# A change to a kernel

A Trainium2 kernel in raw Bass. Each change is traced through the code before it is run; then its result is given, and at the end why.

## The inputs

The reference program's inputs, by name, type and shape:

~~~text
x: float32 [16, 128, 1024]
ctx_4096: float32 [16, 128, 1024]
L0_xattn_Wq: float32 [1024, 1024]
L0_xattn_Wk: float32 [1024, 256]
L0_xattn_Wv: float32 [1024, 256]
L0_xattn_Wo: float32 [1024, 1024]
L0_ffn_w_gate: float32 [512, 1024]
L0_ffn_s_wgate: float32 [512]
L0_ffn_w_up: float32 [512, 1024]
L0_ffn_s_wup: float32 [512]
L0_ffn_w_down: float32 [1024, 512]
L0_ffn_s_wdown: float32 [1024]
L0_ffn_inv_gate: float32 [1024]
L0_ffn_inv_up: float32 [1024]
L0_ffn_inv_inter: float32 [512]
~~~

## The kernel

This version passes the check below. Parts that the changes do not touch are left out, as marked.

~~~python
from contextlib import ExitStack
import concourse.bass as bass
from concourse import mybir
F32 = mybir.dt.float32
F16 = mybir.dt.float16
BF16 = mybir.dt.bfloat16
ALU = mybir.AluOpType
ACT = mybir.ActivationFunctionType
AX_X = mybir.AxisListType.X
P = 128
NB = 16
PAIRS = NB // 2
D = 1024
KC = D // P
HD = 32
NKV = 8
REP = 4
NT = 2
KVD = NKV * HD
FF = 512
FC = FF // P
SPLIT = 3 * HD
WSCALE = 64.0
UNSCALE = 1.0 / WSCALE
SM_SCALE = float(HD) ** -0.5
EPS = 1e-5
QMAX = 127.0
# ... lines 28 to 33 stand in the diff
S1_HI = {n: i for i, n in enumerate(["k0", "k1", "x00", "x01", "x10", "x11", "q0", "q1", "q2", "q3"])}
NH1 = len(S1_HI)
S3 = {n: i for i, n in enumerate(
    ["wo00", "wo01", "wo10", "wo11"] +
    [f"{n}{b}" for b in range(2) for n in ("tg", "gate", "tu", "up", "ti", "dna", "dnb")])}
def build(nc, x, ctx_t, wq, wk, wv, wo, w_gate, w_up, w_down,
          s_wgate, s_wup, s_wdown, inv_gate, inv_up, inv_inter, out):
    with ExitStack() as stack:
        def sb(name, shape, dt):
# ... lines 43 to 49 stand in the diff
        wgu_sb = [sb(f"w_{n}", [P, KC, FF], F16) for n in ("gate", "up")]
        wd_sb = sb("w_down_sb", [P, FC, D], F16)
        inv_sb = [sb(f"inv_{n}", [P, D], F32) for n in ("gate", "up")]
        invi_sb = sb("inv_inter_sb", [P, FF], F32)
        sgu_sb = [sb(f"s_{n}", [P, FF], F32) for n in ("gate", "up")]
        sd_sb = sb("s_down", [P, D], F32)
        ident32 = sb("ident32", [P, P], F32)
        ident16 = sb("ident16", [P, P], F16)
        ones32 = sb("ones32", [P, HD], F32)
        minus_half = sb("minus_half", [P, 1], F32)
        inp = [sb(f"inp{b}", [P, D], F32) for b in range(2)]
        act_t = {h: sb(f"act_t_{h}", [P, KC, 2, P], F16) for h in ("hi", "lo")}
        k_st = {h: sb(f"k_st_{h}", [P, 2, NT, P], F16) for h in ("hi", "lo")}
        q_st = {h: sb(f"q_st_{h}", [P, 2, NT, REP * P], F16) for h in ("hi", "lo")}
# ... lines 64 to 68 left out
        k_stack = sb("k_stack", [P, 4, NT, P], F16)
        q_stack = sb("q_stack", [P, 4, NT, REP * P], F16)
        v_cur = sb("v_cur", [P, KVD], F32)
        neg_max = sb("neg_max", [P, NKV * REP], F16)
        probs = sb("probs", [P, 4, REP * P], F32)
        o_norm = sb("o_norm", [P, REP * P], F32)
        o_t = {h: sb(f"o_t_{h}", [P, 2, NT, REP, P], F16) for h in ("hi", "lo")}
        x2 = [sb(f"x2_{b}", [P, D], F32) for b in range(2)]
        xb = sb("xb", [P, D], BF16)
        xs = sb("xs", [P, D], F32)
        code_g = sb("code_g", [P, D], F16)
        codes = [code_g, xb.ap().bitcast(F16) if hasattr(xb, "ap") else xb[:, :].bitcast(F16)]
        q_t = sb("q_t", [P, KC, P], F16)
        g_buf = sb("g_buf", [P, FF], F32)
        u_buf = sb("u_buf", [P, FF], F32)
        t_buf = sb("t_buf", [P, FF], F32)
        inter = sb("inter", [P, FF], BF16)
# ... lines 86 to 89 left out
        amax = sb("amax", [P, 3], F32)
        scale = sb("scale", [P, 3], F32)
        rscale = sb("rscale", [P, 3], F32)
        bank1 = [stack.enter_context(nc.psum_tensor(f"bank1_{i}", [P, 512], F32)) for i in range(2)]
        bank_s = [stack.enter_context(nc.psum_tensor(f"bank_s{i}", [P, 512], F32)) for i in range(2)]
        bank_o = stack.enter_context(nc.psum_tensor("bank_o", [P, 512], F32))
        bank_d = stack.enter_context(nc.psum_tensor("bank_d", [P, 512], F32))
        bank3 = [stack.enter_context(nc.psum_tensor(f"bank3_{i}", [P, 512], F32)) for i in range(2)]
# ... lines 98 to 109 stand in the diff
        ctx_hi = sem("ctx_hi")
        ctx_split = sem("ctx_split")
        s1_full = sem("s1_full")
        s1_hi = sem("s1_hi")
        s1_free = sem("s1_free")
        ln1_part = sem("ln1_part")
        ln1_var = sem("ln1_var")
        ln1_eps = sem("ln1_eps")
# ... lines 118 to 140 left out
        rounded = sem("rounded")
        code_ready = sem("code_ready")
        tq_full = sem("tq_full")
# ... lines 144 to 148 left out
        inter_ready = sem("inter_ready")
        xi_ready = sem("xi_ready")
        rounded_i = sem("rounded_i")
        code_i_ready = sem("code_i_ready")
# ... lines 153 to 156 left out
        def needed(value):
            return not isinstance(value, int) or value > 0
        def passed(eng, p):
            if not isinstance(p, int):
                eng.sem_inc(waits_passed, 1)
        def is_first(p):
            return isinstance(p, int) and p == 0
        def of_pair(step):
            return lambda p, *args: None if p is None else step(p, *args)
        def iterations(eng, iteration):
            iteration(0, None, None)
            iteration(1, 0, None)
            iteration(2, 1, 0)
            with eng.Fori(2, PAIRS - 1) as i:
                iteration(i + 1, i, i - 1)
            iteration(None, PAIRS - 1, PAIRS - 2)
            iteration(None, None, PAIRS - 1)
# ... lines 174 to 201 stand in the diff
                    sp.wait_ge(s1_full, N1 * (p - 1) + S1[f"x{b}1"] + 1)
                    passed(sp, p)
                sp.dma_start(inp[b][:, :], ctx_t[2 * p + b]).then_inc(ctx_loaded[b], 16)
            @of_pair
            def load_x(p, b):
                sp.wait_ge(ctx_split, 2 * p + b + 1)
                passed(sp, p)
                sp.dma_start(inp[b][:, :], x[2 * p + b]).then_inc(x_loaded[b], 16)
            @of_pair
            def load_res(p, b):
                if needed(16 * p):
# ... lines 213 to 222 stand in the diff
                r = 2 * p + b
                sp.wait_ge(s1_free, N1 * p + S1["k1"] + 1)
                passed(sp, p)
                if needed(8 * r):
                    sp.wait_ge(st_full, 8 * r)
                    passed(sp, p)
                for g in range(4):
                    rows = slice(HD * g, HD * g + HD)
                    for i, h in enumerate(("hi", "hi", "lo")):
                        sp.dma_start(k_stack[HD * i:HD * i + HD, g, :, :], k_st[h][rows, b, :, :]).then_inc(k_stacked, 16)
            @of_pair
            def fill_v(p, b):
                sp.wait_ge(s1_free, N1 * p + S1["v1"] + 1)
                passed(sp, p)
                if needed(2 * (2 * p + b)):
                    sp.wait_ge(pv_full, 2 * (2 * p + b))
                    passed(sp, p)
                sp.dma_start(v_cur[:, :], v_st[:, b, :]).then_inc(v_stacked, 16)
            @of_pair
            def fill_q(p, b):
                sp.wait_ge(s1_free, N1 * p + S1["q3"] + 1)
                passed(sp, p)
                for g in range(4):
# ... lines 246 to 269 stand in the diff
                fill_q(cur, 0)
                load_res(prv, 0)
                load_res(prv, 1)
                if not is_first(nxt):
                    load_ctx(nxt, 0)
                    load_ctx(nxt, 1)
                fill_k(cur, 1)
                fill_v(cur, 1)
                fill_q(cur, 1)
                if not is_first(nxt):
                    load_x(nxt, 0)
                    load_x(nxt, 1)
            iterations(sp, iteration)
            for b in range(2):
                sp.wait_ge(stored[b], 16 * PAIRS)
        @block.tensor
        def _(pe):
            def bank_of(p, name):
                n = S1[name]
                if needed(N1 * p + n - 1):
                    pe.wait_ge(s1_free, N1 * p + n - 1)
                return bank1[n % 2]
            @of_pair
            def k(p, c, part):
                bank = bank1[S1[f"k{c}"] % 2]
                if part == 0:
# ... lines 296 to 302 stand in the diff
                                               act_t[m][:, kc, :, :].rearrange("p b n -> p (b n)"),
                                               start=(kc == 0 and (a, m) == PARTS[0]),
                                               stop=(kc == KC - 1 and (a, m) == PARTS[-1]))
                if part == 1:
                    ins.then_inc(s1_full, 1)
            @of_pair
# ... lines 309 to 315 stand in the diff
                                               start=(kc == 0 and (a, m) == PARTS[0]),
                                               stop=(kc == KC - 1 and (a, m) == PARTS[-1]))
                ins.then_inc(s1_full, 1)
            @of_pair
            def xt(p, b, half):
                bank = bank_of(p, f"x{b}{half}")
                pe.wait_ge(xn_ready, 2 * p + b + 1)
                for c in range(4):
                    kc = 4 * half + c
                    ins = nc.tensor.transpose(bank[:, c * P:(c + 1) * P], inp[b][:, kc * P:(kc + 1) * P], ident32[:, :])
                ins.then_inc(s1_full, 1)
            @of_pair
            def q(p, item, part):
                bank = bank1[S1[f"q{item}"] % 2][:, :].rearrange("p (b j n) -> p b j n", b=2, j=2)
                if part == 0:
# ... lines 331 to 342 stand in the diff
                    ins.then_inc(s1_full, 1)
            @of_pair
            def s(p, b, g):
                r = 2 * p + b
                if g == 0:
                    pe.wait_ge(k_stacked, 192 * (r + 1))
                    pe.wait_ge(q_stacked, 192 * (r + 1))
                if g < 2:
                    if needed(8 * r - 1 + g):
                        pe.wait_ge(exp_done, 8 * r - 1 + g)
                else:
                    if needed(8 * r + g - 1):
                        pe.wait_ge(max_done, 8 * r + g - 1)
                for j in range(REP):
                    ins = nc.tensor.matmul(bank_s[g % 2][:, j * P:(j + 1) * P],
                                           q_stack[0:SPLIT, g % 4, g // 4, j * P:(j + 1) * P],
                                           k_stack[0:SPLIT, g % 4, g // 4, :], start=True, stop=True)
                ins.then_inc(s_full, 1)
            @of_pair
            def st(p, b, g):
# ... lines 363 to 365 left out
                if g >= 2:
                    if needed(8 * r + g - 1):
# ... lines 368 to 370 left out
                for j in range(REP):
                    h = REP * g + j
                    ins = nc.tensor.matmul(bank_s[g % 2][:, j * P:(j + 1) * P],
                                           neg_max[:, h:h + 1].broadcast_to([P, P]), ident16[:, :],
                                           start=False, stop=(j == REP - 1), skip_group_check=True)
                ins.then_inc(st_full, 1)
            @of_pair
            def pv(p, b, t):
                r = 2 * p + b
                pe.wait_ge(v_stacked, 16 * (r + 1))
                if needed(2 * r + t):
                    pe.wait_ge(norm_done, 2 * r + t)
                pe.wait_ge(exp_done, 8 * r + 4 * t + 4)
                for g in range(4):
                    rows = slice(HD * g, HD * g + HD)
                    nc.tensor.matmul(bank_o[rows, :], v_cur[:, (4 * t + g) * HD:(4 * t + g + 1) * HD],
                                     probs[:, g, :], start=True, stop=True, tile_position=(0, HD * g))
                for g in range(4):
                    rows = slice(HD * g, HD * g + HD)
                    ins = nc.tensor.matmul(bank_d[rows, :], ones32[:, :], probs[:, g, :],
                                           start=True, stop=True, tile_position=(0, HD * g))
                ins.then_inc(pv_full, 1)
            @of_pair
            def wo_(p, b, n, c0, c1):
                r = 2 * p + b
                idx = S3[f"wo{b}{n}"]
                if c0 == 0:
                    pe.wait_ge(o_split, 2 * r + 2)
                    if b == 0:
                        if needed(4 * p - 1 + n):
                            pe.wait_ge(dn_scaled, 4 * p - 1 + n)
                    else:
# ... lines 403 to 409 stand in the diff
                                               wo_sb[m][:, c, n * 512:(n + 1) * 512],
                                               start=(c == 0 and (a, m) == PARTS[0]),
                                               stop=(c == KC - 1 and (a, m) == PARTS[-1]))
                if c1 == KC:
                    ins.then_inc(wo_full, 1)
            @of_pair
            def tq(p, b, side):
                r = 2 * p + b
                u = "gu".index(side)
                bank = bank3[S3[f"t{side}{b}"] % 2][:, :].bitcast(F16)
                pe.wait_ge(code_ready, 2 * r + u + 1)
# ... lines 421 to 426 left out
                for kc in range(KC):
                    ins = nc.tensor.transpose(bank[:, kc * P:(kc + 1) * P], codes[u][:, kc * P:(kc + 1) * P], ident16[:, :])
                ins.then_inc(tq_full, 1)
            @of_pair
            def gu(p, b, name):
                r = 2 * p + b
                u = ("gate", "up").index(name)
                bank = bank3[S3[f"{name}{b}"] % 2]
                pe.wait_ge(qt_ready, 3 * r + u + 1)
                if u == 1:
                    pe.wait_ge(gu_scaled, 2 * r + 1)
                elif b == 0:
                    pe.wait_ge(resid, 4 * p + 4)
# ... lines 440 to 446 stand in the diff
                ins.then_inc(gu_full, 1)
            @of_pair
            def ti(p, b):
                r = 2 * p + b
                bank = bank3[S3[f"ti{b}"] % 2][:, :].bitcast(F16)
                pe.wait_ge(code_i_ready, r + 1)
                pe.wait_ge(qt_ready, 3 * r + 2)
                for c in range(FC):
                    ins = nc.tensor.transpose(bank[:, c * P:(c + 1) * P], inter[:, c * P:(c + 1) * P].bitcast(F16), ident16[:, :])
                ins.then_inc(tq_full, 1)
            @of_pair
            def dn(p, b, n):
                r = 2 * p + b
                bank = bank3[S3[f"dn{'ab'[n]}{b}"] % 2]
# ... lines 461 to 466 stand in the diff
                ins.then_inc(dn_full, 1)
            pe.wait_ge(consts_ready, 4)
            def iteration(nxt, cur, prv):
                wo_(prv, 0, 0, 0, 8)
                wo_(prv, 0, 1, 0, 8)
                wo_(prv, 1, 0, 0, 8)
                for g in range(8):
                    wo_(prv, 1, 1, g, g + 1)
# ... lines 475 to 515 left out
        def s1_target(tiles, name):
            bank = bank1[S1[name] % 2]
            if name[0] == "k":
                return tiles["k"][:, :, int(name[1]), :], bank[:, 0:2 * P].rearrange("p (b n) -> p b n", b=2)
            if name[0] == "x":
                b, half = int(name[1]), int(name[2])
                return tiles["x"][:, 4 * half:4 * half + 4, b, :], bank[:, :].rearrange("p (c n) -> p c n", c=4)
            item = int(name[1])
            t, jp = item // 2, item % 2
            return tiles["q"][:, :, t, jp * 256:(jp + 1) * 256], bank[:, :].rearrange("p (b n) -> p b n", b=2)
        hi_tiles = {"k": k_st["hi"], "x": act_t["hi"], "q": q_st["hi"]}
        lo_tiles = {"k": k_st["lo"], "x": act_t["lo"], "q": q_st["lo"]}
        @block.scalar
        def _(act):
            @of_pair
            def hi(p, name):
                dst, src = s1_target(hi_tiles, name)
                act.wait_ge(s1_full, N1 * p + S1[name] + 1)
                if name[0] == "k":
                    if needed(192 * 2 * p):
                        act.wait_ge(k_stacked, 192 * 2 * p)
                if name[0] == "q":
                    if needed(192 * 2 * p):
                        act.wait_ge(q_stacked, 192 * 2 * p)
                nc.scalar.activation(dst, src, ACT.Copy, scale=1.0 if name[0] == "x" else UNSCALE).then_inc(s1_hi, 1)
# ... lines 541 to 546 stand in the diff
                act.wait_ge(st_full, 8 * r + g + 1)
                nc.scalar.activation(probs[:, g % 4, :], bank_s[g % 2][:, :], ACT.Exp, scale=SM_SCALE).then_inc(exp_done, 1)
            @of_pair
            def o_hi_(p, b, t):
                r = 2 * p + b
                act.wait_ge(norm_done, 2 * r + t + 1)
                if needed(2 * r - 2):
                    act.wait_ge(wo_full, 2 * r - 2)
                nc.scalar.copy(o_t["hi"][:, b, t, :, :].rearrange("p j n -> p (j n)"), o_norm[:, :]).then_inc(o_hi, 1)
            @of_pair
            def qt(p, b, u):
                r = 2 * p + b
                name = ("tg", "tu", "ti")[u]
                n = (KC, KC, FC)[u]
                bank = bank3[S3[f"{name}{b}"] % 2][:, :].bitcast(F16)
                act.wait_ge(tq_full, 3 * r + u + 1)
                if u == 0:
                    if needed(2 * r):
                        act.wait_ge(dn_full, 2 * r)
                else:
                    if needed(2 * r + u):
                        act.wait_ge(gu_full, 2 * r + u)
                nc.scalar.copy(q_t[:, 0:n, :].rearrange("p c n -> p (c n)"), bank[:, 0:n * P]).then_inc(qt_ready, 1)
            @of_pair
            def tanh(p, b):
                r = 2 * p + b
                act.wait_ge(gu_scaled, 2 * r + 1)
# ... lines 574 to 614 stand in the diff
                exp(cur, 1, 5)
                exp(cur, 1, 6)
                hi(nxt, "q3")
                exp(cur, 1, 7)
                o_hi_(cur, 1, 1)
            iterations(act, iteration)
        @block.vector
        def _(dve):
            @of_pair
            def lo(p, name):
                dst, src = s1_target(lo_tiles, name)
                high, _ = s1_target(hi_tiles, name)
                dve.wait_ge(s1_hi, NH1 * p + S1_HI[name] + 1)
                nc.vector.scalar_tensor_tensor(dst, src, 1.0 if name[0] == "x" else UNSCALE, high,
                                               ALU.mult, ALU.subtract).then_inc(s1_free, 1)
            @of_pair
            def v(p, b):
                dve.wait_ge(s1_full, N1 * p + S1[f"v{b}"] + 1)
                if needed(16 * 2 * p):
                    dve.wait_ge(v_stacked, 16 * 2 * p)
                nc.vector.tensor_scalar(v_st[:, b, :], bank1[S1[f"v{b}"] % 2][:, 0:KVD], UNSCALE, None,
                                        ALU.mult).then_inc(s1_free, 1)
            def stats(src, st_, mv, veps, part, var, r, b):
                for h in range(2):
                    nc.vector.bn_stats(st_[:, b, h, :], src[:, h * 512:(h + 1) * 512]).then_inc(part, 1)
                dve.wait_ge(part, 3 * r + 2)
                passed(dve, r)
# ... lines 642 to 645 left out
            def ln1_stats(p, b):
                r = 2 * p + b
                dve.wait_ge(x_loaded[b], 16 * (p + 1))
                stats(inp[b], st1, mv1, veps1, ln1_part, ln1_var, r, b)
            @of_pair
            def ln1_apply(p, b):
                r = 2 * p + b
                dve.wait_ge(ln1_rstd, r + 1)
                nc.vector.tensor_scalar(inp[b][:, :], inp[b][:, :], mv1[:, b, 0:1], rstd1[:, b:b + 1],
                                        ALU.subtract, ALU.mult).then_inc(xn_ready, 1)
            @of_pair
            def max_(p, b, g):
                r = 2 * p + b
                if g == 0:
                    if needed(8 * r):
                        dve.wait_ge(st_full, 8 * r)
                dve.wait_ge(s_full, 8 * r + g + 1)
                nc.vector.tensor_reduce(neg_max[:, REP * g:REP * g + REP],
                                        bank_s[g % 2][:, :].rearrange("p (j n) -> p j n", j=REP),
                                        AX_X, ALU.max, negate=True).then_inc(max_done, 1)
            @of_pair
            def norm(p, b, t):
                r = 2 * p + b
                dve.wait_ge(pv_full, 2 * r + t + 1)
                if needed(2 * r + t):
# ... lines 671 to 673 left out
                nc.vector.tensor_tensor(o_norm[:, :], bank_o[:, :], o_norm[:, :], ALU.mult).then_inc(norm_done, 1)
            @of_pair
            def resid_(p, b, n):
# ... lines 677 to 681 left out
                nc.vector.scalar_tensor_tensor(x2[b][:, cols], bank3[S3[f"wo{b}{n}"] % 2][:, :], UNSCALE, x2[b][:, cols],
                                               ALU.mult, ALU.add).then_inc(resid, 1)
            @of_pair
            def ln2_stats(p, b):
                r = 2 * p + b
                dve.wait_ge(resid, 2 * r + 2)
                stats(x2[b], st2, mv2, veps2, ln2_part, ln2_var, r, b)
            @of_pair
            def ln2_apply(p, b):
                r = 2 * p + b
                dve.wait_ge(ln2_rstd, r + 1)
                if needed(3 * r - 1):
                    dve.wait_ge(tq_full, 3 * r - 1)
                nc.vector.tensor_scalar(xb[:, :], x2[b][:, :], mv2[:, b, 0:1], rstd2[:, b:b + 1],
                                        ALU.subtract, ALU.mult).then_inc(xb_ready, 1)
            def dynamic_scale(src, r, u):
                nc.vector.tensor_reduce(amax[:, u:u + 1], src, AX_X, ALU.max,
                                        apply_absolute_value=True).then_inc(amax_step, 1)
                dve.wait_ge(amax_step, 9 * r + 3 * u + 1)
                nc.vector.tensor_scalar(scale[:, u:u + 1], amax[:, u:u + 1], 1.0 / QMAX, 1e-8,
                                        ALU.mult, ALU.max).then_inc(amax_step, 1)
                dve.wait_ge(amax_step, 9 * r + 3 * u + 2)
                nc.vector.reciprocal(rscale[:, u:u + 1], scale[:, u:u + 1]).then_inc(amax_step, 1)
                dve.wait_ge(amax_step, 9 * r + 3 * u + 3)
            @of_pair
            def quant(p, b, u):
                r = 2 * p + b
                dve.wait_ge(xs_ready, 2 * r + u + 1)
                dynamic_scale(xs[:, :], r, u)
                nc.vector.tensor_scalar(xs[:, :], xs[:, :], rscale[:, u:u + 1], ROUND, ALU.mult, ALU.add).then_inc(rounded, 1)
            @of_pair
            def gscale(p, b, u):
                r = 2 * p + b
                dve.wait_ge(gu_full, 2 * r + u + 1)
                if needed(2 * r - 1 + u):
# ... lines 717 to 722 stand in the diff
            def swiglu(p, b):
                r = 2 * p + b
                dve.wait_ge(tanh_done, r + 1)
                nc.vector.scalar_tensor_tensor(g_buf[:, :], t_buf[:, :], 1.0, g_buf[:, :],
                                               ALU.add, ALU.mult).then_inc(swiglu_step, 1)
                dve.wait_ge(swiglu_step, 2 * r + 1)
                dve.wait_ge(gu_scaled, 2 * r + 2)
                nc.vector.scalar_tensor_tensor(u_buf[:, :], g_buf[:, :], 0.5, u_buf[:, :],
                                               ALU.mult, ALU.mult).then_inc(swiglu_step, 1)
                dve.wait_ge(swiglu_step, 2 * r + 2)
                if needed(3 * r):
                    dve.wait_ge(tq_full, 3 * r)
                nc.vector.tensor_scalar(inter[:, :], u_buf[:, :], LIMIT, -LIMIT, ALU.min, ALU.max).then_inc(inter_ready, 1)
# ... lines 736 to 741 stand in the diff
            @of_pair
            def dn(p, b, n):
                r = 2 * p + b
                dve.wait_ge(dn_full, 2 * r + n + 1)
                if n == 0:
                    dve.wait_ge(inter_ready, r + 1)
# ... lines 748 to 758 stand in the diff
                ln2_apply(prv, 0)
                resid_(prv, 1, 0)
                max_(cur, 0, 0)
                max_(cur, 0, 1)
                quant(prv, 0, 0)
                max_(cur, 0, 2)
                max_(cur, 0, 3)
                max_(cur, 0, 4)
                quant(prv, 0, 1)
                max_(cur, 0, 5)
                max_(cur, 0, 6)
                max_(cur, 0, 7)
                resid_(prv, 1, 1)
                ln2_stats(prv, 1)
                ln2_apply(prv, 1)
                gscale(prv, 0, 0)
                gscale(prv, 0, 1)
                swiglu(prv, 0)
# ... lines 777 to 782 stand in the diff
                v(nxt, 1)
                ln1_stats(nxt, 0)
                ln1_apply(nxt, 0)
                ln1_stats(nxt, 1)
                ln1_apply(nxt, 1)
                quant(prv, 1, 0)
                dn(prv, 0, 0)
                dn(prv, 0, 1)
                lo(nxt, "x00")
# ... lines 792 to 797 stand in the diff
                swiglu(prv, 1)
                max_(cur, 1, 0)
                max_(cur, 1, 1)
# ... lines 801 to 813 stand in the diff
                lo(nxt, "q3")
                norm(cur, 1, 1)
            iterations(dve, iteration)
        @block.gpsimd
        def _(pool):
# ... lines 819 to 830 stand in the diff
            def rstd(veps, dst, var, done, r, b):
                pool.wait_ge(var, r + 1)
                nc.gpsimd.tensor_tensor(dst[:, b:b + 1], veps[:, b:b + 1], minus_half[:, :], ALU.pow).then_inc(done, 1)
            @of_pair
            def rstd1_(p, b):
                rstd(veps1, rstd1, ln1_var, ln1_rstd, 2 * p + b, b)
            @of_pair
            def rstd2_(p, b):
                rstd(veps2, rstd2, ln2_var, ln2_rstd, 2 * p + b, b)
            @of_pair
# ... lines 841 to 858 stand in the diff
                pool.wait_ge(o_hi, 2 * r + t + 1)
# ... lines 860 to 876 stand in the diff
                for n in range(2):
                    cols = slice(n * 512, (n + 1) * 512)
                    pool.wait_ge(dn_scaled, 2 * r + n + 1)
                    nc.gpsimd.tensor_tensor(x2[b][:, cols], x2[b][:, cols], (g_buf, u_buf)[n][:, :],
                                            ALU.add).then_inc(fin_half, 1)
                pool.wait_ge(fin_half, 2 * r + 2)
                pool.dma_start(out[2 * p + b], x2[b][:, :]).then_inc(stored[b], 16)
            nc.gpsimd.memset(ident32[:, :], 0.0).then_inc(consts_ready, 1)
            nc.gpsimd.memset(ones32[:, :], 1.0).then_inc(consts_ready, 1)
            pool.wait_ge(consts_ready, 2)
            nc.gpsimd.affine_select(out=ident32[:, :], in_=ident32[:, :], compare_op=ALU.not_equal, fill=1.0,
                                    base=0, pattern=[[-1, P]], channel_multiplier=1).then_inc(consts_ready, 1)
# ... lines 889 to 934 stand in the diff
            iterations(pool, iteration)
def kernel(**inputs):
    import numpy as np
    import concourse.bacc as bacc
    from concourse.bass_utils import run_bass_kernel_spmd
    a = {k: np.asarray(v) for k, v in inputs.items()}
    def on_partitions(w):
        k, n = w.shape
        return w.reshape(k // P, P, n).transpose(1, 0, 2).reshape(P, -1)
    wq = a["L0_xattn_Wq"].reshape(D, NT, 4, REP, HD).transpose(0, 1, 3, 2, 4).reshape(D, D)
    wo = a["L0_xattn_Wo"].reshape(NT, 4, REP, HD, D).transpose(0, 2, 1, 3, 4).reshape(D, D)
# ... lines 946 to 952 stand in the diff
        "s_wgate": a["L0_ffn_s_wgate"], "s_wup": a["L0_ffn_s_wup"], "s_wdown": a["L0_ffn_s_wdown"],
        "inv_gate": a["L0_ffn_inv_gate"], "inv_up": a["L0_ffn_inv_up"], "inv_inter": a["L0_ffn_inv_inter"],
    }
    nc = bacc.Bacc("TRN2", target_bir_lowering=False, num_devices=1)
    given, args = {}, []
    for name, value in arrays.items():
        value = np.ascontiguousarray(value)
        given[f"in_{name}"] = value
        args.append(nc.dram_tensor(f"in_{name}", value.shape, mybir.dt.from_np(value.dtype), kind="ExternalInput").ap())
# ... lines 962 to 965 left out
~~~

## The check

Each version is built for the chip and then run in the instruction-level simulator with its race detector on. The run must end, and the outputs must be finite and agree with the reference within bounds. A version can fail by a data race, a semaphore race, a deadlock, NaN or inf, wrong values, a read of memory that it has not written, or a refusal by the build. The simulator fills memory that was never written with NaN and refuses most reads of bytes that still belong to an earlier tile.

## Change 1, to the kernel above

~~~diff
--- before.py
+++ after.py
@@ -28,6 +28,7 @@
 LIMIT = 10.0
 ROUND = 12582912.0
 PIECE = 1024
+SLOTS = 5
 PARTS = (("hi", "hi"), ("hi", "lo"), ("lo", "hi"))
 S1 = {n: i for i, n in enumerate(["k0", "k1", "v0", "v1", "x00", "x01", "x10", "x11", "q0", "q1", "q2", "q3"])}
 N1 = len(S1)
@@ -43,7 +44,7 @@
             return stack.enter_context(nc.sbuf_tensor(name, shape, dt))
         def sem(name):
             return stack.enter_context(nc.semaphore(name))
-        wq_sb = {h: sb(f"wq_{h}", [P, KC, 2 * REP, P], F16) for h in ("hi", "lo")}
+        wq_sb = {h: sb(f"wq_{h}", [P, 2 * REP, KC, P], F16) for h in ("hi", "lo")}
         wk_sb = {h: sb(f"wk_{h}", [P, KC, NT, P], F16) for h in ("hi", "lo")}
         wv_sb = {h: sb(f"wv_{h}", [P, KC, KVD], F16) for h in ("hi", "lo")}
         wo_sb = {h: sb(f"wo_{h}", [P, 2 * REP, D], F16) for h in ("hi", "lo")}
@@ -98,12 +99,9 @@
         waits_passed = sem("waits_passed")
         consts_ready = sem("consts_ready")
         rows_loaded = sem("rows_loaded")
-        wa_loaded = [sem(f"wa_loaded{i}") for i in range(3)]
-        wb_loaded = [sem(f"wb_loaded{i}") for i in range(2)]
-        wa_hi = sem("wa_hi")
-        wa_lo = sem("wa_lo")
-        wb_hi = sem("wb_hi")
-        wb_done = sem("wb_done")
+        w_loaded = [sem(f"w_loaded{i}") for i in range(SLOTS)]
+        w_hi = sem("w_hi")
+        w_lo = sem("w_lo")
         ctx_loaded = [sem(f"ctx_loaded{b}") for b in range(2)]
         x_loaded = [sem(f"x_loaded{b}") for b in range(2)]
         res_loaded = [sem(f"res_loaded{b}") for b in range(2)]
@@ -174,28 +172,29 @@
         def pieces(dram, dst, n):
             return [(dram[:, c * PIECE:(c + 1) * PIECE], {h: v[:, c * PIECE:(c + 1) * PIECE] for h, v in dst.items()})
                     for c in range(n)]
-        split_a = (pieces(wk, {h: v[:, :, :, :].rearrange("p a b c -> p (a b c)") for h, v in wk_sb.items()}, 2)
-                   + pieces(wv, {h: v[:, :, :].rearrange("p a b -> p (a b)") for h, v in wv_sb.items()}, 2)
-                   + pieces(wq, {h: v[:, :, :, :].rearrange("p a b c -> p (a b c)") for h, v in wq_sb.items()}, 8))
-        split_b = (pieces(wo, {h: v[:, :, :].rearrange("p a b -> p (a b)") for h, v in wo_sb.items()}, 8)
-                   + pieces(w_gate, {"hi": wgu_sb[0][:, :, :].rearrange("p a b -> p (a b)")}, 4)
-                   + pieces(w_up, {"hi": wgu_sb[1][:, :, :].rearrange("p a b -> p (a b)")}, 4)
-                   + pieces(w_down, {"hi": wd_sb[:, :, :].rearrange("p a b -> p (a b)")}, 4))
-        probs_flat = probs[:, :, :].rearrange("p a b -> p (a b)")
-        slot_a = [probs_flat[:, 0:PIECE], probs_flat[:, PIECE:2 * PIECE], x2[0][:, :]]
-        slot_b = [x2[1][:, :], xs[:, :]]
-        NA, NBP = len(split_a), len(split_b)
+        def flat(t):
+            return t[:, :, :].rearrange("p a b -> p (a b)") if len(t.shape) == 3 else t[:, :, :, :].rearrange("p a b c -> p (a b c)")
+        split = [(dram, {h: flat(v) for h, v in dst.items()}, n) for dram, dst, n in
+                 ((wk, wk_sb, 2), (wv, wv_sb, 2), (wq, wq_sb, 8), (wo, wo_sb, 8))]
+        whole = [(w_gate, {"hi": flat(wgu_sb[0])}, 4), (w_up, {"hi": flat(wgu_sb[1])}, 4), (w_down, {"hi": flat(wd_sb)}, 4)]
+        weights = [piece for w in split + whole for piece in pieces(*w)]
+        W_K, W_V, W_Q, W_O, W_GATE, W_UP, W_DOWN = 0, 2, 4, 12, 20, 24, 28
+        NW, NSPLIT = len(weights), W_GATE
+        slots = [x2[0][:, :], x2[1][:, :], xs[:, :], flat(probs)[:, 0:PIECE], flat(probs)[:, PIECE:2 * PIECE]]
+        slot_of, uses = [], []
+        for n in range(NW):
+            slot_of.append(n % SLOTS if n < W_O else (n - W_O) % 3)
+            uses.append(slot_of[:n + 1].count(slot_of[n]))
         block = stack.enter_context(nc.Block())
         @block.sync
         def _(sp):
-            def load_a(n):
-                if needed(n - 3 + 1):
-                    sp.wait_ge(wa_lo, n - 3 + 1)
-                sp.dma_start(slot_a[n % 3], split_a[n][0]).then_inc(wa_loaded[n % 3], 16)
-            def load_b(n):
-                if needed(n - 2 + 1):
-                    sp.wait_ge(wb_done, n - 2 + 1)
-                sp.dma_start(slot_b[n % 2], split_b[n][0]).then_inc(wb_loaded[n % 2], 16)
+            def load_piece(n):
+                earlier = [m for m in range(n) if slot_of[m] == slot_of[n]]
+                if earlier and earlier[-1] < NSPLIT:
+                    sp.wait_ge(w_lo, earlier[-1] + 1)
+                if earlier and earlier[-1] >= NSPLIT:
+                    sp.wait_ge(w_hi, earlier[-1] + 1)
+                sp.dma_start(slots[slot_of[n]], weights[n][0]).then_inc(w_loaded[slot_of[n]], 16)
             @of_pair
             def load_ctx(p, b):
                 if needed(N1 * (p - 1) + S1[f"x{b}1"] + 1):
@@ -213,10 +212,7 @@
                     sp.wait_ge(stored[b], 16 * p)
                     passed(sp, p)
                 if is_first(p):
-                    sp.wait_ge(wa_lo, NA)
-                    passed(sp, p)
-                    sp.wait_ge(wb_done, NBP)
-                    passed(sp, p)
+                    sp.wait_ge(w_hi, NW)
                 sp.dma_start(x2[b][:, :], x[2 * p + b]).then_inc(res_loaded[b], 16)
             @of_pair
             def fill_k(p, b):
@@ -246,24 +242,21 @@
                     rows = slice(HD * g, HD * g + HD)
                     for i, h in enumerate(("hi", "lo", "hi")):
                         sp.dma_start(q_stack[HD * i:HD * i + HD, g, :, :], q_st[h][rows, b, :, :]).then_inc(q_stacked, 16)
-            for n in range(2):
-                load_a(n)
             load_ctx(0, 0)
-            load_a(2)
+            load_piece(0)
             load_ctx(0, 1)
-            for n in range(3, NA):
-                load_a(n)
-                if n == 6:
-                    load_b(0)
-                    load_b(1)
+            for n in range(1, 6):
+                load_piece(n)
             load_x(0, 0)
             load_x(0, 1)
+            for n in range(6, 20):
+                load_piece(n)
             rows = [(inv_sb[0], inv_gate), (inv_sb[1], inv_up), (invi_sb, inv_inter),
                     (sgu_sb[0], s_wgate), (sgu_sb[1], s_wup), (sd_sb, s_wdown)]
-            for n in range(2, NBP):
-                load_b(n)
             for dst, src in rows:
                 sp.dma_start(dst[:, :], src.partition_broadcast(P)).then_inc(rows_loaded, 16)
+            for n in range(20, NW):
+                load_piece(n)
             def iteration(nxt, cur, prv):
                 fill_k(cur, 0)
                 fill_v(cur, 0)
@@ -296,7 +289,7 @@
                     bank_of(p, f"k{c}")
                     pe.wait_ge(ctx_split, 2 * p + 2)
                     if is_first(p):
-                        pe.wait_ge(wa_lo, 2)
+                        pe.wait_ge(w_lo, W_V)
                 for kc in range(4 * part, 4 * part + 4):
                     for a, m in PARTS:
                         ins = nc.tensor.matmul(bank[:, 0:2 * P], wk_sb[a][:, kc, c, :],
@@ -309,7 +302,7 @@
             def v(p, b):
                 bank = bank_of(p, f"v{b}")
                 if is_first(p):
-                    pe.wait_ge(wa_lo, 4)
+                    pe.wait_ge(w_lo, W_Q)
                 for kc in range(KC):
                     for a, m in PARTS:
                         ins = nc.tensor.matmul(bank[:, 0:KVD], act_t[a][:, kc, b, :], wv_sb[m][:, kc, :],
@@ -331,12 +324,12 @@
                     bank_of(p, f"q{item}")
                     if item == 0:
                         pe.wait_ge(s1_free, N1 * p + S1["x11"] + 1)
-                        if is_first(p):
-                            pe.wait_ge(wa_lo, NA)
+                    if is_first(p):
+                        pe.wait_ge(w_lo, W_Q + 2 * (item + 1))
                 jj = part // 2
                 for kc in range(4 * (part % 2), 4 * (part % 2) + 4):
                     for a, m in PARTS:
-                        ins = nc.tensor.matmul(bank[:, :, jj, :], wq_sb[a][:, kc, 2 * item + jj, :], act_t[m][:, kc, :, :],
+                        ins = nc.tensor.matmul(bank[:, :, jj, :], wq_sb[a][:, 2 * item + jj, kc, :], act_t[m][:, kc, :, :],
                                                start=(kc == 0 and (a, m) == PARTS[0]),
                                                stop=(kc == KC - 1 and (a, m) == PARTS[-1]))
                 if part == 3:
@@ -403,7 +396,7 @@
                         if needed(4 * p + 1 + n):
                             pe.wait_ge(resid, 4 * p + 1 + n)
                     if is_first(p):
-                        pe.wait_ge(wb_done, 8)
+                        pe.wait_ge(w_lo, W_GATE)
                 for c in range(c0, c1):
                     for a, m in PARTS:
                         ins = nc.tensor.matmul(bank3[idx % 2][:, :], o_t[a][:, b, c // REP, c % REP, :],
@@ -440,7 +433,7 @@
                 else:
                     pe.wait_ge(dn_scaled, 4 * p + 2)
                 if is_first(p):
-                    pe.wait_ge(wb_done, NBP)
+                    pe.wait_ge(w_hi, (W_UP, W_DOWN)[u])
                 for kc in range(KC):
                     ins = nc.tensor.matmul(bank[:, :], q_t[:, kc, :], wgu_sb[u][:, kc, :],
                                            start=(kc == 0), stop=(kc == KC - 1))
@@ -461,6 +454,8 @@
                 pe.wait_ge(qt_ready, 3 * r + 3)
                 if n == 0:
                     pe.wait_ge(gu_scaled, 2 * r + 2)
+                if is_first(p):
+                    pe.wait_ge(w_hi, NW)
                 for c in range(FC):
                     ins = nc.tensor.matmul(bank[:, :], q_t[:, c, :], wd_sb[:, c, n * 512:(n + 1) * 512],
                                            start=(c == 0), stop=(c == FC - 1))
@@ -541,6 +536,8 @@
             @of_pair
             def exp(p, b, g):
                 r = 2 * p + b
+                if g == 0 and is_first(r):
+                    act.wait_ge(w_lo, W_O)
                 if g % 4 == 0:
                     if needed(2 * r + g // 4):
                         act.wait_ge(pv_full, 2 * r + g // 4)
@@ -574,41 +571,79 @@
                 if needed(r):
                     act.wait_ge(code_i_ready, r)
                 nc.scalar.activation(t_buf[:, :], g_buf[:, :], ACT.Tanh, scale=0.5).then_inc(tanh_done, 1)
-            for n, (_, dst) in enumerate(split_a):
-                act.wait_ge(wa_loaded[n % 3], 16 * (n // 3 + 1))
-                nc.scalar.activation(dst["hi"], slot_a[n % 3], ACT.Copy, scale=WSCALE).then_inc(wa_hi, 1)
-            act.wait_ge(wa_lo, NA)
+            @of_pair
+            def ctx_hi_(p, b):
+                act.wait_ge(ctx_loaded[b], 16 * (p + 1))
+                if needed(N1 * p):
+                    act.wait_ge(s1_full, N1 * p)
+                src = inp[b][:, :].rearrange("p (c n) -> p c n", c=KC)
+                nc.scalar.copy(act_t["hi"][:, :, b, :], src).then_inc(ctx_hi, 1)
+            @of_pair
+            def code(p, b, u):
+                r = 2 * p + b
+                if u == 0 and needed(3 * r - 2):
+                    act.wait_ge(tq_full, 3 * r - 2)
+                act.wait_ge(rounded, 2 * r + u + 1)
+                nc.scalar.activation(codes[u][:, :], xs[:, :], ACT.Copy, bias=-ROUND).then_inc(code_ready, 1)
+            @of_pair
+            def code_i(p, b):
+                act.wait_ge(rounded_i, 2 * p + b + 1)
+                nc.scalar.activation(inter[:, :].bitcast(F16), t_buf[:, :], ACT.Copy, bias=-ROUND).then_inc(code_i_ready, 1)
+            def weights_hi(p, first, last):
+                if is_first(p):
+                    for n in range(first, last):
+                        act.wait_ge(w_loaded[slot_of[n]], 16 * uses[n])
+                        nc.scalar.activation(weights[n][1]["hi"], slots[slot_of[n]], ACT.Copy,
+                                             scale=WSCALE if n < NSPLIT else 1.0).then_inc(w_hi, 1)
             def iteration(nxt, cur, prv):
+                ctx_hi_(nxt, 0)
+                weights_hi(nxt, 0, 1)
+                ctx_hi_(nxt, 1)
+                weights_hi(nxt, 1, 6)
+                code(prv, 0, 0)
                 exp(cur, 0, 0)
                 qt(prv, 0, 0)
                 exp(cur, 0, 1)
+                code(prv, 0, 1)
                 exp(cur, 0, 2)
                 qt(prv, 0, 1)
                 exp(cur, 0, 3)
                 tanh(prv, 0)
                 exp(cur, 0, 4)
+                weights_hi(cur, 20, 24)
                 o_hi_(cur, 0, 0)
                 exp(cur, 0, 5)
                 hi(nxt, "k0")
                 exp(cur, 0, 6)
                 exp(cur, 0, 7)
+                weights_hi(cur, 24, 28)
                 hi(nxt, "k1")
+                weights_hi(nxt, 6, 8)
                 o_hi_(cur, 0, 1)
+                code_i(prv, 0)
                 qt(prv, 0, 2)
+                code(prv, 1, 0)
                 hi(nxt, "x00")
                 hi(nxt, "x01")
                 hi(nxt, "x10")
                 hi(nxt, "x11")
+                weights_hi(nxt, 8, 12)
                 qt(prv, 1, 0)
+                code(prv, 1, 1)
                 qt(prv, 1, 1)
                 tanh(prv, 1)
                 hi(nxt, "q0")
+                weights_hi(nxt, 12, 14)
+                weights_hi(cur, 28, 32)
                 hi(nxt, "q1")
+                weights_hi(nxt, 14, 16)
                 exp(cur, 1, 0)
                 exp(cur, 1, 1)
                 exp(cur, 1, 2)
                 hi(nxt, "q2")
+                weights_hi(nxt, 16, 20)
                 exp(cur, 1, 3)
+                code_i(prv, 1)
                 qt(prv, 1, 2)
                 exp(cur, 1, 4)
                 o_hi_(cur, 1, 0)
@@ -717,6 +752,8 @@
                     dve.wait_ge(fin_half, 2 * r - 1 + u)
                 bank = bank3[S3[f"{('gate', 'up')[u]}{b}"] % 2]
                 dst = (g_buf, u_buf)[u]
+                if is_first(p):
+                    dve.wait_ge(rows_loaded, 16 * 6)
                 nc.vector.scalar_tensor_tensor(dst[:, :], bank[:, :], scale[:, u:u + 1], sgu_sb[u][:, :],
                                                ALU.mult, ALU.mult).then_inc(gu_scaled, 1)
             @of_pair
@@ -736,6 +773,8 @@
             @of_pair
             def quant_i(p, b):
                 r = 2 * p + b
+                dve.wait_ge(inter_ready, r + 1)
+                nc.vector.tensor_tensor(t_buf[:, :], inter[:, :], invi_sb[:, :], ALU.mult).then_inc(xi_ready, 1)
                 dve.wait_ge(xi_ready, r + 1)
                 dynamic_scale(t_buf[:, :], r, 2)
                 nc.vector.tensor_scalar(t_buf[:, :], t_buf[:, :], rscale[:, 2:3], ROUND, ALU.mult, ALU.add).then_inc(rounded_i, 1)
@@ -748,11 +787,14 @@
                 bank = bank3[S3[f"dn{'ab'[n]}{b}"] % 2]
                 nc.vector.scalar_tensor_tensor((g_buf, u_buf)[n][:, :], bank[:, :], scale[:, 2:3],
                                                sd_sb[:, n * 512:(n + 1) * 512], ALU.mult, ALU.mult).then_inc(dn_scaled, 1)
-            for n, (_, dst) in enumerate(split_a):
-                dve.wait_ge(wa_hi, n + 1)
-                nc.vector.scalar_tensor_tensor(dst["lo"], slot_a[n % 3], WSCALE, dst["hi"],
-                                               ALU.mult, ALU.subtract).then_inc(wa_lo, 1)
+            def weights_lo(p, first, last):
+                if is_first(p):
+                    for n in range(first, last):
+                        dve.wait_ge(w_hi, n + 1)
+                        nc.vector.scalar_tensor_tensor(weights[n][1]["lo"], slots[slot_of[n]], WSCALE, weights[n][1]["hi"],
+                                                       ALU.mult, ALU.subtract).then_inc(w_lo, 1)
             def iteration(nxt, cur, prv):
+                weights_lo(nxt, 0, 6)
                 resid_(prv, 0, 0)
                 resid_(prv, 0, 1)
                 ln2_stats(prv, 0)
@@ -777,6 +819,7 @@
                 norm(cur, 0, 0)
                 lo(nxt, "k0")
                 lo(nxt, "k1")
+                weights_lo(nxt, 6, 8)
                 quant_i(prv, 0)
                 norm(cur, 0, 1)
                 v(nxt, 0)
@@ -792,6 +835,7 @@
                 lo(nxt, "x01")
                 lo(nxt, "x10")
                 lo(nxt, "x11")
+                weights_lo(nxt, 8, 12)
                 quant(prv, 1, 1)
                 gscale(prv, 1, 0)
                 gscale(prv, 1, 1)
@@ -801,13 +845,16 @@
                 max_(cur, 1, 2)
                 max_(cur, 1, 3)
                 lo(nxt, "q0")
+                weights_lo(nxt, 12, 14)
                 quant_i(prv, 1)
                 max_(cur, 1, 4)
                 max_(cur, 1, 5)
                 max_(cur, 1, 6)
                 max_(cur, 1, 7)
                 lo(nxt, "q1")
+                weights_lo(nxt, 14, 16)
                 lo(nxt, "q2")
+                weights_lo(nxt, 16, 20)
                 norm(cur, 1, 0)
                 dn(prv, 1, 0)
                 dn(prv, 1, 1)
@@ -819,12 +866,7 @@
             @of_pair
             def ctx(p, b):
                 r = 2 * p + b
-                pool.wait_ge(ctx_loaded[b], 16 * (p + 1))
-                if needed(N1 * p):
-                    pool.wait_ge(s1_full, N1 * p)
-                    passed(pool, p)
                 src = inp[b][:, :].rearrange("p (c n) -> p c n", c=KC)
-                nc.gpsimd.tensor_copy(act_t["hi"][:, :, b, :], src).then_inc(ctx_hi, 1)
                 pool.wait_ge(ctx_hi, r + 1)
                 nc.gpsimd.tensor_tensor(act_t["lo"][:, :, b, :], src, act_t["hi"][:, :, b, :],
                                         ALU.subtract).then_inc(ctx_split, 1)
@@ -841,18 +883,11 @@
             def xs_(p, b, u):
                 r = 2 * p + b
                 pool.wait_ge(xb_ready, r + 1)
+                if is_first(p):
+                    pool.wait_ge(rows_loaded, 16 * 6)
                 if needed(2 * r + u):
                     pool.wait_ge(code_ready, 2 * r + u)
                 nc.gpsimd.tensor_tensor(xs[:, :], xb[:, :], inv_sb[u][:, :], ALU.mult).then_inc(xs_ready, 1)
-            @of_pair
-            def code(p, b, u):
-                r = 2 * p + b
-                if u == 0:
-                    if needed(3 * r - 2):
-                        pool.wait_ge(tq_full, 3 * r - 2)
-                pool.wait_ge(rounded, 2 * r + u + 1)
-                passed(pool, p)
-                nc.gpsimd.tensor_scalar(codes[u][:, :], xs[:, :], ROUND, None, ALU.subtract).then_inc(code_ready, 1)
             @of_pair
             def o_lo(p, b, t):
                 r = 2 * p + b
@@ -860,17 +895,6 @@
                 nc.gpsimd.tensor_tensor(o_t["lo"][:, b, t, :, :].rearrange("p j n -> p (j n)"), o_norm[:, :],
                                         o_t["hi"][:, b, t, :, :].rearrange("p j n -> p (j n)"),
                                         ALU.subtract).then_inc(o_split, 1)
-            @of_pair
-            def xi(p, b):
-                r = 2 * p + b
-                pool.wait_ge(inter_ready, r + 1)
-                nc.gpsimd.tensor_tensor(t_buf[:, :], inter[:, :], invi_sb[:, :], ALU.mult).then_inc(xi_ready, 1)
-            @of_pair
-            def code_i(p, b):
-                pool.wait_ge(rounded_i, 2 * p + b + 1)
-                passed(pool, p)
-                nc.gpsimd.tensor_scalar(inter[:, :].bitcast(F16), t_buf[:, :], ROUND, None,
-                                        ALU.subtract).then_inc(code_i_ready, 1)
             @of_pair
             def fin(p, b):
                 r = 2 * p + b
@@ -889,46 +913,20 @@
             nc.gpsimd.memset(minus_half[:, :], -0.5)
             pool.wait_ge(consts_ready, 3)
             nc.gpsimd.tensor_copy(ident16[:, :], ident32[:, :]).then_inc(consts_ready, 1)
-            def split_piece(n):
-                dst = split_b[n][1]
-                pool.wait_ge(wb_loaded[n % 2], 16 * (n // 2 + 1))
-                if "lo" in dst:
-                    nc.gpsimd.tensor_scalar(slot_b[n % 2], slot_b[n % 2], WSCALE, None, ALU.mult).then_inc(wb_hi, 1)
-                    pool.wait_ge(wb_hi, 2 * n + 1)
-                    nc.gpsimd.tensor_copy(dst["hi"], slot_b[n % 2]).then_inc(wb_hi, 1)
-                    pool.wait_ge(wb_hi, 2 * n + 2)
-                    nc.gpsimd.tensor_tensor(dst["lo"], slot_b[n % 2], dst["hi"], ALU.subtract).then_inc(wb_done, 1)
-                else:
-                    nc.gpsimd.tensor_copy(dst["hi"], slot_b[n % 2]).then_inc(wb_done, 1)
             def iteration(nxt, cur, prv):
                 ctx(nxt, 0)
                 ctx(nxt, 1)
-                if is_first(nxt):
-                    for n in range(4):
-                        split_piece(n)
                 rstd2_(prv, 0)
                 xs_(prv, 0, 0)
-                code(prv, 0, 0)
                 xs_(prv, 0, 1)
-                code(prv, 0, 1)
                 rstd2_(prv, 1)
                 xs_(prv, 1, 0)
                 o_lo(cur, 0, 0)
-                xi(prv, 0)
-                code_i(prv, 0)
                 o_lo(cur, 0, 1)
                 rstd1_(nxt, 0)
                 rstd1_(nxt, 1)
-                if is_first(nxt):
-                    for n in range(4, NBP):
-                        split_piece(n)
-                    pool.wait_ge(rows_loaded, 16 * 6)
-                code(prv, 1, 0)
                 fin(prv, 0)
                 xs_(prv, 1, 1)
-                code(prv, 1, 1)
-                xi(prv, 1)
-                code_i(prv, 1)
                 o_lo(cur, 1, 0)
                 fin(prv, 1)
                 o_lo(cur, 1, 1)
@@ -946,7 +944,7 @@
     arrays = {
         "x": a["x"],
         "ctx_t": a["ctx_4096"].transpose(0, 2, 1).reshape(NB, KC, P, P).transpose(0, 2, 1, 3).reshape(NB, P, D),
-        "wq": on_partitions(wq), "wk": on_partitions(a["L0_xattn_Wk"]), "wv": on_partitions(a["L0_xattn_Wv"]),
+        "wq": on_partitions(wq).reshape(P, KC, 2 * REP, P).transpose(0, 2, 1, 3).reshape(P, -1), "wk": on_partitions(a["L0_xattn_Wk"]), "wv": on_partitions(a["L0_xattn_Wv"]),
         "wo": on_partitions(wo),
         "w_gate": on_partitions(a["L0_ffn_w_gate"].T), "w_up": on_partitions(a["L0_ffn_w_up"].T),
         "w_down": on_partitions(a["L0_ffn_w_down"].T),
~~~

### Trace

1. Hunks in order.
- Adds `SLOTS = 5`. `wq_sb` becomes `[P, 2 * REP, KC, P]`, the same byte count.
- `wa_*`/`wb_*` are replaced by `w_loaded[5]`, `w_hi`, `w_lo`.
- One `weights` list of pieces, with slots `x2[0]`, `x2[1]`, `xs` and two halves of `probs`. `load_piece` replaces `load_a`/`load_b`.
- `load_res` on the first pair waits `w_hi` at NW.
- The sync prologue is reordered, with pieces 20 and up last.
- PE waits in k, v, q, wo_, gu and dn are renamed; q indexes `wq_sb` by item first.
- ACT: `exp` gains a wait on `w_lo`; `ctx_hi_`, `code`, `code_i` and `weights_hi` are new and placed in `iteration`.
- DVE: `rows_loaded` wait in `gscale`; `quant_i` takes over the `xi` product; `weights_lo` is new.
- Pool: loses the ctx copy, `code`, `xi`, `code_i` and `split_piece`; `xs_` waits `rows_loaded`.
- Host: `wq` is transposed.

2. Piece numbering. wk is 0-1, wv 2-3, wq 4-11, wo 12-19, gate 20-23, up 24-27, down 28-31, so NW = 32 and NSPLIT = 20. These match the `W_*` constants. Slots are n % 5 for n < 12 and (n - 12) % 3 after that. Pieces 12, 13, 14 take slots 0, 1, 2; piece 20 takes 8 % 3 = 2; 21 takes 0; 22 takes 1; 23 takes 11 % 3 = 2.

3. Does the q matmul read the bytes its wait covers? A 1024-column piece of `wq_sb` is one `2 * item + jj` entry of KC * P = 1024 columns. Item 0 uses pieces 4 and 5 and waits `w_lo` 6; item 3 uses 10 and 11 and waits 12. The host's `reshape(P, KC, 2 * REP, P).transpose(0, 2, 1, 3)` gives the same layout. These agree.

4. Slot reuse for the early pieces. Piece 5 (slot 0) follows 0 and waits `w_lo` 1. Piece 12 follows 10 and waits 11; 14 follows 7 and waits 8; 15 follows 12 and waits 13. `w_lo` n+1 comes from DVE after it waited `w_hi` n+1, so both readers have finished. Each slot has its own load semaphore and the wait is `16 * uses[n]`, so no two in-flight loads share one, as the Trainium skill's DMA page requires.

5. Can iteration(0, None, None) finish? ACT does `ctx_hi_` 0, piece 0, `ctx_hi_` 1, pieces 1-5, k0, k1, 6-7, x00-x11, 8-11, q0, 12-13, q1, 14-15, q2, 16-19, q3. DVE follows the same shape. On sync, `load_x(0, 0)` waits `ctx_split` 1, which pool gives after `ctx_hi` 1. Piece 17 follows 14 and waits `w_lo` 15, whose DVE work sits after `lo(nxt, "q1")`. PE q1 needs only `w_lo` 8. Iteration 0 completes, and `w_hi` and `w_lo` both reach 20.

6. How far does sync get before its loop? The tail of its prologue is:
`for n in range(20, NW): load_piece(n)`, and only afterwards `def iteration` and `iterations(sp, iteration)`. Piece 20 follows 17 (slot 2) and waits `w_lo` 18, met. Piece 21 follows 18 and waits 19; piece 22 follows 19 and waits 20, both met. Piece 23 follows 20, and `earlier[-1] >= NSPLIT` holds, so `sp.wait_ge(w_hi, 21)`. Sync stands there until ACT has converted piece 20.

7. Who raises `w_hi` to 21? The only increment is in `weights_hi`. The calls on `nxt` cover 0 to 20 exclusive. Piece 20 is in `weights_hi(cur, 20, 24)`, guarded by `is_first(p)`. In iteration 0 `cur` is None and `isinstance(None, int)` is false, so nothing is emitted. The call comes alive in iteration(1, 0, None), placed after `exp(cur, 0, 4)`.

8. Does ACT get past `exp(0, 0, 4)` while sync is stopped? With r = 0 and g = 4, `needed(2 * r + g // 4)` is needed(1), so ACT waits `pv_full` 1. `pv(0, 0, 0)` on PE begins with `pe.wait_ge(v_stacked, 16 * (r + 1))`, that is 16. `v_stacked` is incremented only by the DMA in `fill_v`, called on sync inside `iteration` for `cur`. Its first emission is in iteration(1, 0, None), behind the blocked `load_piece(23)`. The fourth condition of `pv`, `exp_done` 4, is beside the point because the first already fails.

9. A second path shows the same cycle. `exp(0, 0, 0)` waits `st_full` 1, while `s(0, 0, 0)` waits `k_stacked` 192, fed only by `fill_k`, also behind piece 23. The PE order in lines 475 to 515 is left out, but step 8 does not depend on it: no order of PE instructions can supply `v_stacked`. The sync engine's stream is in program order, so a later fill cannot overtake the wait. The circle is: sync wait `w_hi` 21, ACT `exp(0, 0, 4)`, PE `pv(0, 0, 0)`, sync `fill_v(0, 0)`.

10. Remaining places, briefly. `exp` writes `probs`, the slots of pieces 3, 4, 8 and 9; `act.wait_ge(w_lo, W_O)` at 12 covers them. `load_res` overwrites `x2` after `w_hi` 32, and `xs_` is behind the residual chain that starts there.

11. `code` on ACT: `Copy` with bias `-ROUND` computes in fp32, giving the integer exactly before the F16 write. For u = 0 it waits `tq_full` 3r - 2, the previous row's tg transpose; for u = 1 the overwrite of `xb` follows `rounded` 2r + 2, hence both `xs_` reads. In `quant_i`, `t_buf` is written after `inter_ready` and read after `xi_ready`. `ctx_hi_` keeps the `s1_full` wait that pool had. No hazard emerges there.

12. Weighing. The slot, layout and quantiser edits hold on the printed lines. The placement of the last loads closes a wait circle that every schedule meets: pieces 20-22 load, piece 23 never issues, and all engines stop in iteration(1, 0, None). No earlier race, bad operand or unwritten read was found before that point. The forecast is a deadlock.

Verdict before the run: it deadlocks (chance of passing: 3 in 100).

### Result

The version deadlocked.

~~~text
DeadlockException: Deadlock detected!
simulate(): machine quiescent with 28 timeline(s) still parked — deadlock:
  core 0 I-106: parked on SemWait { wait: SyncWait { sync_type: semaphore, id: 108, ant_name: Some("w_hi"), wait_mode: sem_ge_imm, wait_value: Some(21), wait_reg: None }, receive_overhead_ns: 0 }
  core 0 I-3762: parked on SemWait { wait: SyncWait { sync_type: semaphore, id: 110, ant_name: Some("ctx_loaded0"), wait_mode: sem_ge_imm, wait_value: Some(32), wait_reg: None }, receive_overhead_ns: 4 }
  core 0 I-4436: parked on SemWait { wait: SyncWait { sync_type: semaphore, id: 129, ant_name: Some("s_full"), wait_mode: sem_ge_imm, wait_value: Some(1), wait_reg: None }, receive_overhead_ns: 7 }
  core 0 I-5480: parked on SemWait { wait: SyncWait { sync_type: semaphore, id: 116, ant_name: Some("ctx_hi"), wait_mode: sem_ge_imm, wait_value: Some(3), wait_reg: None }, receive_overhead_ns: 35 }
[cut]
~~~

## Trying a fix

Steps 6 and 7 found it: I-106 is sync at `w_hi` 21 before piece 23. The other printed waits, `ctx_loaded0` 32 on ACT, `ctx_hi` 3 on Pool and `s_full` 1 on DVE, follow; the message is cut. Loads 23 to 31 must follow the loop work that their counts need.

~~~diff
--- before.py
+++ after.py
@@ -256,5 +256,5 @@
             for dst, src in rows:
                 sp.dma_start(dst[:, :], src.partition_broadcast(P)).then_inc(rows_loaded, 16)
-            for n in range(20, NW):
+            for n in range(20, 23):
                 load_piece(n)
             def iteration(nxt, cur, prv):
@@ -267,4 +267,7 @@
                     load_ctx(nxt, 0)
                     load_ctx(nxt, 1)
+                if is_first(cur):
+                    for n in range(23, 31):
+                        load_piece(n)
                 fill_k(cur, 1)
                 fill_v(cur, 1)
@@ -273,4 +276,6 @@
                     load_x(nxt, 0)
                     load_x(nxt, 1)
+                if is_first(cur):
+                    load_piece(31)
             iterations(sp, iteration)
             for b in range(2):
~~~

Pieces 23 to 30 need `w_hi` 21 to 28, which ACT gives by the batch after `exp(cur, 0, 7)`; the first fills and `load_ctx` now precede them. Piece 31 needs 29, behind `hi(nxt, "q0")`, so it follows `load_x`. Slot counts stay as they were. The risk is a second fault, in the left-out PE order or in the quantiser work moved to ACT, that the first hid. Chance of passing: 80 in 100.

The patched version deadlocked.

~~~text
DeadlockException: Deadlock detected!
simulate(): machine quiescent with 57 timeline(s) still parked — deadlock:
  core 0 I-146: parked on SemWait { wait: SyncWait { sync_type: semaphore, id: 108, ant_name: Some("w_hi"), wait_mode: sem_ge_imm, wait_value: Some(25), wait_reg: None }, receive_overhead_ns: 0 }
  core 0 I-3793: parked on SemWait { wait: SyncWait { sync_type: semaphore, id: 126, ant_name: Some("k_stacked"), wait_mode: sem_ge_imm, wait_value: Some(384), wait_reg: None }, receive_overhead_ns: 8 }
  core 0 I-3795: parked on DeviceAcquire { device: Engine { engine: Activation, component: WAIT_STAGE }, role: OTHER, parts: DeviceParts { mask: 65535, mode: 0 } }
  core 0 I-3797: parked on DeviceAcquire { device: Engine { engine: Activation, component: WAIT_STAGE }, role: OTHER, parts: DeviceParts { mask: 65535, mode: 0 } }
[cut]
~~~

### A second try, on top of the first

The first fault is gone, but the patch fell short. I-146 waits for `w_hi` 25, the count for piece 27, which reuses the slot of piece 24. ACT converts piece 24 in `weights_hi(cur, 24, 28)`, after `hi(nxt, "k0")`. For p = 1 that call waits for `k_stacked` 192 * 2 = 384, the wait of I-3793, and row 1 gets there only through `fill_k(cur, 1)`, which the patch left behind piece 27. The rest of the message is cut. Pieces 23 to 26 need at most `w_hi` 24, given before `hi(nxt, "k0")`, so they stay. Pieces 27 to 30 must follow `fill_k(cur, 1)`. Piece 31 already follows `fill_q(cur, 1)`, which feeds the like wait of `hi(nxt, "q0")` for `q_stacked` 384.

~~~diff
--- before.py
+++ after.py
@@ -268,7 +268,10 @@
                     load_ctx(nxt, 1)
                 if is_first(cur):
-                    for n in range(23, 31):
+                    for n in range(23, 27):
                         load_piece(n)
                 fill_k(cur, 1)
+                if is_first(cur):
+                    for n in range(27, 31):
+                        load_piece(n)
                 fill_v(cur, 1)
                 fill_q(cur, 1)
~~~

`fill_k(cur, 1)` needs `st_full` 8, for which the exponentials before `hi(nxt, "k0")` likely suffice, as in the passing kernel. Then ACT reaches pieces 24 to 27 and gives the counts 25 to 28 that pieces 27 to 30 need, with no later fill. Piece 31 comes after all fills and `load_x`. What remains is the left-out PE order and any fault in the moved quantiser that both deadlocks hid. Chance of passing: 82 in 100.

The patched version passed the check.

The pass confirms that all 32 pieces load and convert and that no second fault in the left-out PE order or the moved quantiser work stops the check; the patched version was not run on a chip. The patch cures the fault. It moves pieces 23 to 31 out of the prologue, where piece 23 could never issue, and holds row 1's `fill_v` and `fill_q` behind `w_hi` 28. "Pieces 27 to 30 must follow `fill_k(cur, 1)`" holds only with the conversions where they are. The second forecast's "likely" was a guess at left-out lines.

## Why change 1 failed

The deciding rule comes from the code: an unmet wait holds its engine's stream, and here the increment that would meet it lies behind another wait which the held stream has to feed. At the start of ACT's iteration 1 that feed is `load_ctx(1, 0)`, which stood in sync's loop behind the blocked prologue.

The second fault follows the same rule one iteration deep. On one queue, a load that waits for a conversion must be issued after every fill or other load that ACT needs on its way to that conversion. With the conversions where they are, the loads have to be interleaved with the fills and cannot go in one block after `load_ctx`.

The kernel before the change converted `split_a` ahead of ACT's and DVE's loops and `split_b` on Pool under `is_first(nxt)`, so no conversion waited for a DMA from sync's loop and its prologue drained. The cycle is in the program's own semaphores, so a chip would hang too (not run).

The trace in hindsight. Steps 6 and 7 decided it. Step 8, with step 9's "ACT `exp(0, 0, 4)`", puts the stop at the wrong wait: ACT parks earlier, at `ctx_hi_(1, 0)`. Even past that, `exp(0, 0, 0)` on `st_full` 1 would come first. The `pv` and `exp` circles are real dependencies, but ACT never reaches them. Neither they nor the rest of the trace looked at `hi(nxt, "k0")`, whose wait on `k_stacked` stopped the first try. Step 8 also says "The fourth condition of `pv`"; `exp_done` is the third wait written. Step 1 lists `dn` among the renamed PE waits; its `pe.wait_ge(w_hi, NW)` is new, since the old `dn` had no weight wait. Step 12's "all engines stop in iteration(1, 0, None)" is false for sync, which stops in its prologue. Step 10's "behind the residual chain" rests on left-out lines. The first result agrees that piece 23 never issues, and the patched version's pass settles that iteration 0 completes.

To carry over. When a load loop reuses slots, find for each reuse wait the iteration that emits its increment, and list from the top of that iteration every wait which the same queue must feed after the load. Do this for each piece again when the loads are moved.
